# Reordering the Pool engine's first-layer statistics: three scale-and-shift computations, their semaphore targets, and a later slot for one of them

A Trainium2 kernel in raw Bass, reviewed for correctness before it was run.

## The reference

~~~python
import numpy as np
import jax
import jax.numpy as jnp
def _softmax(x, axis=-1):
    return jax.nn.softmax(x, axis=axis)
def _gelu(x):
    return jax.nn.gelu(x, approximate=True)
def _silu(x):
    return jax.nn.silu(x)
def _sigmoid(x):
    return jax.nn.sigmoid(x)
def _layernorm(x, axis=-1, eps=1e-05):
    m = jnp.mean(x, axis=axis, keepdims=True)
    v = jnp.var(x, axis=axis, keepdims=True)
    return (x - m) / jnp.sqrt(v + eps)
def _scatter_add(tgt, idx, src, axis=0):
    return tgt.at[idx].add(src)
def _segment_sum(src, seg, n):
    return jax.ops.segment_sum(src, seg, n)
kernel_name = 'mk_sandwich_d2_jaxref_r8_0720e9'
def setup_inputs(seed: int=0):
    np.random.seed(seed)
    _w = jnp.asarray
    def _L0_attn_setup():
        import jax, jax.numpy as jnp
        import numpy as np
        D_MODEL = 256
        N_HEADS = 16
        D_K = 128
        EPS = 1e-05
        ROPE_BASE = 10000.0
        def rope(x):
            b, s, h, d = x.shape
            d2 = d // 2
            theta = 1.0 / ROPE_BASE ** (jnp.arange(0, d, 2, dtype=jnp.float32) / d)
            pos = jnp.arange(s, dtype=jnp.float32)
            freqs = pos[:, None] * theta[None, :]
            freqs = jnp.concatenate([freqs, freqs], axis=-1)
            cos = jnp.cos(freqs)[None, :, None, :]
            sin = jnp.sin(freqs)[None, :, None, :]
            x_rot = jnp.concatenate([-x[..., d2:], x[..., :d2]], axis=-1)
            return x * cos + x_rot * sin
        key = jax.random.key(seed)
        ks = jax.random.split(key, 10)
        hd = N_HEADS * D_K
        def xavier(k, shape):
            fan_in, fan_out = (shape[1], shape[0])
            lim = np.sqrt(6.0 / (fan_in + fan_out))
            return jax.random.uniform(k, shape, jnp.float32, -lim, lim)
        return {'h': jax.random.normal(ks[0], (2, 256, D_MODEL), jnp.float32), 'wq': xavier(ks[1], (hd, D_MODEL)), 'bq': jnp.zeros((hd,), jnp.float32), 'wk': xavier(ks[2], (hd, D_MODEL)), 'bk': jnp.zeros((hd,), jnp.float32), 'wv': xavier(ks[3], (hd, D_MODEL)), 'bv': jnp.zeros((hd,), jnp.float32), 'wo': xavier(ks[4], (D_MODEL, hd)), 'bo': jnp.zeros((D_MODEL,), jnp.float32), 'ln_g': jnp.ones((D_MODEL,), jnp.float32), 'ln_b': jnp.zeros((D_MODEL,), jnp.float32)}
    _L0_attn_in = _L0_attn_setup()
    def _L0_ffn_setup():
        import jax, jax.numpy as jnp
        import numpy as np
        BLOCK_SIZE = 32
        HIDDEN_SIZE = 256
        MLP_DIM = 2048
        NVFP4_LUT = jnp.array([0.0, 0.5, 1.0, 1.5, 2.0, 3.0, 4.0, 6.0, 0.0, -0.5, -1.0, -1.5, -2.0, -3.0, -4.0, -6.0], dtype=jnp.float32)
        def dequant_nvfp4(W_packed, scales, block=BLOCK_SIZE):
            N = W_packed.shape[0]
            low = W_packed & 15
            high = W_packed >> 4 & 15
            idx = jnp.stack([low, high], axis=-1).reshape(N, -1)
            vals = NVFP4_LUT[idx]
            K = vals.shape[1]
            vals = vals.reshape(N, K // block, block) * scales[:, :, None]
            return vals.reshape(N, K)
        key = jax.random.key(seed)
        ks = jax.random.split(key, 7)
        x = jax.random.normal(ks[0], (4, 32, HIDDEN_SIZE), dtype=jnp.float32)
        gate_W_packed = jax.random.randint(ks[1], (MLP_DIM, HIDDEN_SIZE // 2), 0, 32, dtype=jnp.int32)
        gate_scales = jax.random.uniform(ks[2], (MLP_DIM, HIDDEN_SIZE // BLOCK_SIZE), dtype=jnp.float32) * 0.1 + 0.001
        up_W_packed = jax.random.randint(ks[3], (MLP_DIM, HIDDEN_SIZE // 2), 0, 32, dtype=jnp.int32)
        up_scales = jax.random.uniform(ks[4], (MLP_DIM, HIDDEN_SIZE // BLOCK_SIZE), dtype=jnp.float32) * 0.1 + 0.001
        down_W_packed = jax.random.randint(ks[5], (HIDDEN_SIZE, MLP_DIM // 2), 0, 32, dtype=jnp.int32)
        down_scales = jax.random.uniform(ks[6], (HIDDEN_SIZE, MLP_DIM // BLOCK_SIZE), dtype=jnp.float32) * 0.1 + 0.001
        return {'x': x, 'gate_W_packed': gate_W_packed, 'gate_scales': gate_scales, 'up_W_packed': up_W_packed, 'up_scales': up_scales, 'down_W_packed': down_W_packed, 'down_scales': down_scales}
    _L0_ffn_in = _L0_ffn_setup()
    def _L1_attn_setup():
        import jax, jax.numpy as jnp
        import numpy as np
        B, L, D, H = (4, 512, 256, 16)
        HD = D // H
        EPS = 1e-09
        def phi(x):
            return jax.nn.elu(x) + 1.0
        key = jax.random.key(seed)
        k1, k2, k3 = jax.random.split(key, 3)
        x = jax.random.normal(k1, (B, L, D), dtype=jnp.float32)
        W_qkv = jax.random.normal(k2, (3 * D, D), dtype=jnp.float32) * D ** (-0.5)
        W_out = jax.random.normal(k3, (D, D), dtype=jnp.float32) * D ** (-0.5)
        return {'x': x, 'W_qkv': W_qkv, 'W_out': W_out}
    _L1_attn_in = _L1_attn_setup()
    def _L1_ffn_setup():
        import jax, jax.numpy as jnp
        import numpy as np
        HIDDEN = 256
        INTER = 688
        LUT_SIZE = 16
        def _ghost_linear(x, idx, lut):
            w = lut[idx]
            return jnp.einsum('bsh,oh->bso', x, w)
        key = jax.random.key(seed)
        k_x, k_lut, k_g, k_u, k_d = jax.random.split(key, 5)
        x = jax.random.normal(k_x, (2, 512, HIDDEN), dtype=jnp.float32)
        lut = jax.random.normal(k_lut, (LUT_SIZE,), dtype=jnp.float32) * 0.02
        gate_idx = jax.random.randint(k_g, (INTER, HIDDEN), 0, LUT_SIZE, dtype=jnp.int32)
        up_idx = jax.random.randint(k_u, (INTER, HIDDEN), 0, LUT_SIZE, dtype=jnp.int32)
        down_idx = jax.random.randint(k_d, (HIDDEN, INTER), 0, LUT_SIZE, dtype=jnp.int32)
        return {'x': x, 'lut': lut, 'gate_idx': gate_idx, 'up_idx': up_idx, 'down_idx': down_idx}
    _L1_ffn_in = _L1_ffn_setup()
    _d = {'L0_attn_h': _L0_attn_in['h'], 'L0_attn_wq': _L0_attn_in['wq'], 'L0_attn_bq': _L0_attn_in['bq'], 'L0_attn_wk': _L0_attn_in['wk'], 'L0_attn_bk': _L0_attn_in['bk'], 'L0_attn_wv': _L0_attn_in['wv'], 'L0_attn_bv': _L0_attn_in['bv'], 'L0_attn_wo': _L0_attn_in['wo'], 'L0_attn_bo': _L0_attn_in['bo'], 'L0_attn_ln_g': _L0_attn_in['ln_g'], 'L0_attn_ln_b': _L0_attn_in['ln_b'], 'L0_ffn_gate_W_packed': _L0_ffn_in['gate_W_packed'], 'L0_ffn_gate_scales': _L0_ffn_in['gate_scales'], 'L0_ffn_up_W_packed': _L0_ffn_in['up_W_packed'], 'L0_ffn_up_scales': _L0_ffn_in['up_scales'], 'L0_ffn_down_W_packed': _L0_ffn_in['down_W_packed'], 'L0_ffn_down_scales': _L0_ffn_in['down_scales'], 'L1_attn_W_qkv': _L1_attn_in['W_qkv'], 'L1_attn_W_out': _L1_attn_in['W_out'], 'L1_ffn_lut': _L1_ffn_in['lut'], 'L1_ffn_gate_idx': _L1_ffn_in['gate_idx'], 'L1_ffn_up_idx': _L1_ffn_in['up_idx'], 'L1_ffn_down_idx': _L1_ffn_in['down_idx']}
    _x0 = _d['L0_attn_h']
    _d['L0_attn_h'] = jax.random.normal(jax.random.fold_in(jax.random.key(seed), 1), (2, 512, 256), dtype=_x0.dtype)
    del _x0
    return _d
def reference(L0_attn_h, L0_attn_wq, L0_attn_bq, L0_attn_wk, L0_attn_bk, L0_attn_wv, L0_attn_bv, L0_attn_wo, L0_attn_bo, L0_attn_ln_g, L0_attn_ln_b, L0_ffn_gate_W_packed, L0_ffn_gate_scales, L0_ffn_up_W_packed, L0_ffn_up_scales, L0_ffn_down_W_packed, L0_ffn_down_scales, L1_attn_W_qkv, L1_attn_W_out, L1_ffn_lut, L1_ffn_gate_idx, L1_ffn_up_idx, L1_ffn_down_idx):
    def _L0_attn_ref(h, wq, bq, wk, bk, wv, bv, wo, bo, ln_g, ln_b):
        import jax, jax.numpy as jnp
        import numpy as np
        D_MODEL = 256
        N_HEADS = 16
        D_K = 128
        EPS = 1e-05
        ROPE_BASE = 10000.0
        def rope(x):
            b, s, h, d = x.shape
            d2 = d // 2
            theta = 1.0 / ROPE_BASE ** (jnp.arange(0, d, 2, dtype=jnp.float32) / d)
            pos = jnp.arange(s, dtype=jnp.float32)
            freqs = pos[:, None] * theta[None, :]
            freqs = jnp.concatenate([freqs, freqs], axis=-1)
            cos = jnp.cos(freqs)[None, :, None, :]
            sin = jnp.sin(freqs)[None, :, None, :]
            x_rot = jnp.concatenate([-x[..., d2:], x[..., :d2]], axis=-1)
            return x * cos + x_rot * sin
        residual = h
        mu = jnp.mean(h, axis=-1, keepdims=True)
        var = jnp.mean(jnp.square(h - mu), axis=-1, keepdims=True)
        x = (h - mu) * jax.lax.rsqrt(var + EPS) * ln_g + ln_b
        b, s, _ = x.shape
        q = (x @ wq.T + bq).reshape(b, s, N_HEADS, D_K)
        k = (x @ wk.T + bk).reshape(b, s, N_HEADS, D_K)
        v = (x @ wv.T + bv).reshape(b, s, N_HEADS, D_K)
        q = rope(q)
        k = rope(k)
        scale = 1.0 / np.sqrt(D_K)
        attn = jnp.einsum('bihd,bjhd->bhij', q, k) * scale
        causal = jnp.triu(jnp.ones((s, s), dtype=bool), k=1)
        attn = jnp.where(causal[None, None], -jnp.inf, attn)
        attn = jax.nn.softmax(attn, axis=-1)
        o = jnp.einsum('bhij,bjhd->bihd', attn, v).reshape(b, s, N_HEADS * D_K)
        return o @ wo.T + bo + residual
    def _L0_ffn_ref(x, gate_W_packed, gate_scales, up_W_packed, up_scales, down_W_packed, down_scales):
        import jax, jax.numpy as jnp
        import numpy as np
        BLOCK_SIZE = 32
        HIDDEN_SIZE = 256
        MLP_DIM = 2048
        NVFP4_LUT = jnp.array([0.0, 0.5, 1.0, 1.5, 2.0, 3.0, 4.0, 6.0, 0.0, -0.5, -1.0, -1.5, -2.0, -3.0, -4.0, -6.0], dtype=jnp.float32)
        def dequant_nvfp4(W_packed, scales, block=BLOCK_SIZE):
            N = W_packed.shape[0]
            low = W_packed & 15
            high = W_packed >> 4 & 15
            idx = jnp.stack([low, high], axis=-1).reshape(N, -1)
            vals = NVFP4_LUT[idx]
            K = vals.shape[1]
            vals = vals.reshape(N, K // block, block) * scales[:, :, None]
            return vals.reshape(N, K)
        B, S, H = x.shape
        xt = x.reshape(B * S, H)
        Wg = dequant_nvfp4(gate_W_packed, gate_scales)
        Wu = dequant_nvfp4(up_W_packed, up_scales)
        Wd = dequant_nvfp4(down_W_packed, down_scales)
        gate = jnp.einsum('th,nh->tn', xt, Wg)
        up = jnp.einsum('th,nh->tn', xt, Wu)
        gelu = jnp.tanh(0.7978845608028654 * (gate + 0.044715 * gate ** 3)) * gate * 0.5 + gate * 0.5
        inter = gelu * up
        out = jnp.einsum('tn,hn->th', inter, Wd)
        return out.reshape(B, S, H)
    def _L1_attn_ref(x, W_qkv, W_out):
        import jax, jax.numpy as jnp
        import numpy as np
        B, L, D, H = (4, 512, 256, 16)
        HD = D // H
        EPS = 1e-09
        def phi(x):
            return jax.nn.elu(x) + 1.0
        b, l, d = x.shape
        qkv = x @ W_qkv.T
        q, k, v = jnp.split(qkv, 3, axis=-1)
        q = q.reshape(b, l, H, HD).transpose(0, 2, 1, 3)
        k = k.reshape(b, l, H, HD).transpose(0, 2, 1, 3)
        v = v.reshape(b, l, H, HD).transpose(0, 2, 1, 3)
        q = phi(q)
        k = phi(k)
        kv_cumsum = jnp.cumsum(k * v, axis=2)
        k_cumsum = jnp.cumsum(k, axis=2)
        out = q * kv_cumsum / (q * k_cumsum + EPS)
        out = out.transpose(0, 2, 1, 3).reshape(b, l, d)
        return out @ W_out.T * HD ** (-0.5)
    def _L1_ffn_ref(x, lut, gate_idx, up_idx, down_idx):
        import jax, jax.numpy as jnp
        import numpy as np
        HIDDEN = 256
        INTER = 688
        LUT_SIZE = 16
        def _ghost_linear(x, idx, lut):
            w = lut[idx]
            return jnp.einsum('bsh,oh->bso', x, w)
        gate = _ghost_linear(x, gate_idx, lut)
        up = _ghost_linear(x, up_idx, lut)
        h = jax.nn.silu(gate) * up
        return _ghost_linear(h, down_idx, lut)
    x = L0_attn_h
    x = x + _layernorm(_L0_attn_ref(_layernorm(x, axis=-1), L0_attn_wq, L0_attn_bq, L0_attn_wk, L0_attn_bk, L0_attn_wv, L0_attn_bv, L0_attn_wo, L0_attn_bo, L0_attn_ln_g, L0_attn_ln_b), axis=-1)
    x = x + _layernorm(_L0_ffn_ref(_layernorm(x, axis=-1), L0_ffn_gate_W_packed, L0_ffn_gate_scales, L0_ffn_up_W_packed, L0_ffn_up_scales, L0_ffn_down_W_packed, L0_ffn_down_scales), axis=-1)
    x = x + _layernorm(_L1_attn_ref(_layernorm(x, axis=-1), L1_attn_W_qkv, L1_attn_W_out), axis=-1)
    x = x + _layernorm(_L1_ffn_ref(_layernorm(x, axis=-1), L1_ffn_lut, L1_ffn_gate_idx, L1_ffn_up_idx, L1_ffn_down_idx), axis=-1)
    return x
_drawn_inputs = setup_inputs
def setup_inputs(seed=0):
    import zlib
    import numpy as np
    out = dict(_drawn_inputs(seed))
    spreads = {'L0_attn_bq': (0.0, 0.8),
     'L0_attn_bk': (0.0, 0.8),
     'L0_attn_bv': (0.0, 0.1),
     'L0_attn_bo': (0.0, 0.1),
     'L0_attn_ln_g': (1.0, 0.6),
     'L0_attn_ln_b': (0.0, 0.1)}
    factors = {'L0_attn_wq': 4.982, 'L0_attn_wk': 4.585}
    for name, (base, spread) in spreads.items():
        noise = np.random.default_rng([zlib.crc32(name.encode()), seed]).standard_normal(out[name].shape)
        drawn = base * np.exp(spread * noise) if base else spread * noise
        out[name] = jnp.asarray(drawn.astype(out[name].dtype))
    for name, factor in factors.items():
        out[name] = (out[name] * factor).astype(out[name].dtype)
    return out
~~~

## The kernel before

This version passed the check below.

Parts that the change does not touch are left out, as marked.

~~~python
from contextlib import ExitStack
import concourse.bass as bass
from concourse import mybir
ALU = mybir.AluOpType
ACT = mybir.ActivationFunctionType
AX_X = mybir.AxisListType.X
F32 = mybir.dt.float32
F16 = mybir.dt.float16
BF16 = mybir.dt.bfloat16
FP8 = mybir.dt.float8e4
I32 = mybir.dt.int32
U16 = mybir.dt.uint16
U8 = mybir.dt.uint8
P = 128
B, S, D = 2, 512, 256
TPB = S // P
KC = D // P
HEADS, DK = 16, 128
HD = HEADS * DK
LN_EPS = 1e-5
MASKED = -1e30
X_SCALE = 16.0
W_SCALE = 256.0
P_SCALE = 64.0
UNITS = B * HEADS
TRI = TPB * (TPB + 1) // 2
W_COLS = 1024
W_PIECES = HEADS + 2
GROUP = 6
LATE_LOWS = (4, 5, 7, 8, 10, 11, 13, 14, 16, 18, 20, 21)
LOWS_AT = {**{s: (s + 3,) for s in range(-1, GROUP - 3)}, **{s: (GROUP + i,) for i, s in enumerate(LATE_LOWS)}}
FIRST, OTHER = 1, 0
RESIDUAL_STEPS = (8, 9, 10, 11, 12, 13, 14, 15)
X0_NORM_AT = {6: (FIRST, "xa"), 11: (OTHER, "xa")}
BYTES_AT = (23, 24, 27, 28)
X0_TURN_AT = {0: 0, 1: 1}
LOW_HALVES_AT = {-1: ((), ((0, 1), (2, 0))), 0: (((1, 1),), ((3, 0),)), 1: (((2, 1),), ((4, 0),)), 2: (((3, 1),), ((5, 0),)),
                 3: (((4, 1),), ((5, 1),)), **{s: (((GROUP + i, 0),), ((GROUP + i, 1),)) for i, s in enumerate(LATE_LOWS)}}
LOW_HALVES = ((0, 0), (1, 0)) + tuple(p for parts in LOW_HALVES_AT.values() for part in parts for p in part)
FREED_AT = {1: (2,), 2: (3,), 3: (4,), 4: (5, 6), **{s: (GROUP + i,) for i, s in enumerate(LATE_LOWS) if i}}
DONE = GROUP + HEADS
POWER_AT = (DONE + 3, DONE + 7)
UNPACKED_AT = (DONE + 3, DONE + 7)
MLP = 2048
M_TILES = MLP // P
NIBBLES = 2
Q_BLOCK = 32
Q_ROWS = Q_BLOCK // NIBBLES
Q_COLS = 512
Q_PIECES = 3 * MLP // Q_COLS
UNPACK_AT = {2: 3, 4: 4, 7: 5}
SCALED_AT = {0: 4, 1: 5, 3: 6, 4: 7, 5: 8, 6: 9, 8: 10, 9: 11}
HIGH_AT = {0: 3, 1: 4, 2: 5, 4: 6, 5: 7, 6: 8, 7: 9, 9: 10, 10: 11}
ENTRIES_AT = {4: 0, 6: 2, 8: 4, 11: 6}
FP4_AS_FP8 = 64.0
DW = 1024
FT = D // P
ATT_SCALE = 16.0
CUM_EPS = 1e-9
OUT1_SCALE = (D // 16) ** -0.5
FFN_SCALE = 1 / W_SCALE
ATT1_SCALE = OUT1_SCALE / (ATT_SCALE * W_SCALE)
INTER = 688
I_TILES = -(-INTER // P)
LUT = 16
GU_COLS = KC * 2 * INTER
DOWN_COLS = I_TILES * D
HALF = P // 2
CHUNKS = tuple((c, min(512, GU_COLS - c)) for c in range(0, GU_COLS, 512)) + tuple(
    (GU_COLS + c, 512) for c in range(0, DOWN_COLS, 512))
PAIRS = len(CHUNKS)
LOOKUPS = 2 * PAIRS
HIT_AT = {12: 0, 13: 1, 14: 2, 15: 3, 16: 4, 18: 5, 20: 6, 25: 7, 28: 8}
LOOKED_UP_AT = {14: 0, 15: 1, 16: 2, 17: 3, 18: 4, 19: 5, 24: 6, 31: 7, 32: 8}
CODES_AT = {9: 0, 11: 1, 13: 2, 14: 3, 15: 4, 16: 5, 19: 6, 21: 7, 26: 8}
GATE_PAIRS = -(-GU_COLS // 512)
UNIT = S // 2
A_UNITS = 2 * B
ROWS_OF = ((0, TPB), (TPB, 2 * TPB), (TPB, TPB + 2), (TPB + 2, 2 * TPB))
RUN1, RUN2, RUN3, RUN4 = 0, M_TILES, B * M_TILES, B * M_TILES + I_TILES
RUN2_HALF = M_TILES // 2
RUN4_HALF = I_TILES // 2
EVENTS = ((0, 0, "y"), (0, 0, "x"), (0, 1, "y"), (0, 1, "x"), (1, 0, "y"), (1, 0, "x"), (1, 2, "y"), (1, 2, "x"),
          (2, 0, "y"), (2, 0, "x"), (1, 3, "y"), (1, 3, "x"), (2, 2, "y"), (2, 2, "x"), (2, 3, "y"), (2, 3, "x"),
          (3, 0, "y"), (3, 2, "y"), (3, 3, "y"))
SHIFTED = tuple(e for e in EVENTS if e[:2] in ((0, 0), (0, 1), (1, 0), (1, 2), (2, 0), (2, 2)))
COPIED = ((0, 0), (0, 1), (3, 0))
SUMS = ((0, 0), (0, 1), (1, 3), (3, 0), (2, 3), (3, 2), (3, 3))
ADDS = ((0, 1), (1, 0), (1, 2), (2, 0), (1, 3), (2, 2), (2, 3), (3, 0), (3, 2), (3, 3))
TURNS = ((0, 0), (0, 1), (1, 0), (1, 1))
HALF_TURNS = ((2, 0), (2, 1), (2, 2), (3, 0), (3, 1), (2, 3), (3, 2), (3, 3))
def sandwich(nc, x_in, per_head, bqT, bkT, bvT, bo, gT, bT, ropes, w1T, packed, scales, codes, lut, out):
    with ExitStack() as ctx:
        def sb(name, shape, dt):
            return ctx.enter_context(nc.sbuf_tensor(name, shape, dt))
        def sem(name):
            return ctx.enter_context(nc.semaphore(name))
        bank = [ctx.enter_context(nc.psum_tensor(f"bank{i}", [P, 512], F32)) for i in range(8)]
        acc_bank, row_bank, proj_bank, o_bank = bank[0:2], bank[2:6], bank[6], bank[7]
        S_bank, T_bank = row_bank[0:2], row_bank[2:4]
        x = sb("x", [P, B * TPB, D], F32)
        xa = sb("xa", [P, B * TPB, D], F32)
        nrm = sb("nrm", [P, B * TPB, D], F32)
        stats = sb("stats", [P, B * TPB, 6], F32)
        mv = sb("mv", [P, B * TPB, 2], F32)
        mv0 = sb("mv0", [P, TPB, 2], F32)
        std0 = sb("std0", [P, TPB], F32)
        less_mean0 = sb("less_mean0", [P, B, TPB], F32)
        square0 = sb("square0", [P, TPB], F32)
        var0 = sb("var0", [P, 4, TPB], F32)
        rstd0 = sb("rstd0", [P, 4, TPB], F32)
        shift0 = sb("shift0", [P, 4, TPB], F32)
        eps_twice = sb("eps_twice", [P, 1], F32)
        var_eps = sb("var_eps", [P, B * TPB], F32)
        minus_half = sb("minus_half", [P, B * TPB], F32)
        rstd = sb("rstd", [P, B * TPB], F32)
        shift = sb("shift", [P, B * TPB], F32)
        eps_ln = sb("eps_ln", [P, 1], F32)
        unread = sb("unread", [P, 1], F32)
        xT = sb("xT", [P, 2, S], F32)
        stage = sb("stage", [P, 4, W_COLS], F32)
        xTh = sb("xTh", [P, KC, B * S], F16)
# ... lines 123 to 255 left out
        d_rstd0 = sem("d_rstd0")
        a_mean0 = sem("a_mean0")
        a_square0 = sem("a_square0")
        g_var0 = sem("g_var0")
        g_norm0 = sem("g_norm0")
        g_mean0 = sem("g_mean0")
        d_qkl = sem("d_qkl")
# ... lines 263 to 319 left out
        def event(phase, part, what):
            return EVENTS.index((phase, part, what))
        def rows_of(part):
            return range(*ROWS_OF[part])
        def row_slice(part):
            return slice(*ROWS_OF[part])
        def y_halves(phase, part):
            passes = [e[:2] for e in SHIFTED if e[2] == "y"]
            return sum(len(rows_of(q)) // 2 for _, q in passes[:passes.index((phase, part))])
        def x_pass(phase, part):
            return [e[:2] for e in SHIFTED if e[2] == "x"].index((phase, part))
        def turn_bank(phase, b, c):
            return proj_bank if (phase, b) == (1, 0) else side_bank[c]
        def half_bank(phase, u):
            return side_bank[{(2, 1): 1, (3, 1): 1, (2, 3): 1}.get((phase, u), 0)]
        def half_turn(phase, u):
            return B * len(TURNS) + HALF_TURNS.index((phase, u))
        def qkv_bank(u, i):
            return side_bank[((0, 1, 0), (1, 0, 1), (1, 0, 1), (1, 0, 1))[u][i]]
# ... lines 339 to 353 left out
        STEPS = range(-2, UNITS + 2)
# ... lines 355 to 358 left out
        def halves_done(j, half):
            return LOW_HALVES.index((j, half)) + 1
        def lows_done(j):
            return max(halves_done(j, half) for half in range(2))
        def there(u):
            return 0 <= u < UNITS
        def head(u):
            if u < GROUP:
                return FIRST, u, u % 2
            if u < DONE:
                return OTHER, u - GROUP, u % 2
            return FIRST, u - HEADS, u % 2
        def place(b):
            return (FIRST, OTHER).index(b)
        def is_new(u):
            return u < GROUP or 2 * GROUP <= u < DONE
        @block.sync
        def _(sp):
# ... lines 377 to 389 left out
            def turn(u):
                b, h, p = head(u)
                for q in range(TPB):
                    sp.wait_ge(d_pl, TPB * u + q + 1)
                    if q == 0 and u >= 2:
                        sp.wait_ge(t_pv, u - 1)
                    sp.dma_start_transpose(
                        pT[:, p, 0:q + 1, :, q * P:(q + 1) * P].rearrange("p k i n -> p (k i) n"),
                        row_parts[q].rearrange("p k i n -> p (k i n)")).then_inc(s_pT[q], 16)
            for t in (0, 2):
                row = FIRST * TPB + t
                sp.dma_start(x[:, row, :], x_tok[:, row, :]).then_inc(s_first[t], 16)
            load_w(0)
            sp.dma_start(rope[:, :, :], ropes.rearrange("f p s -> p f s")).then_inc(s_rope, 16)
            for dst, src in ((bias_q, bqT), (bias_k, bkT), (bias_v, bvT)):
                sp.dma_start(dst[:, :], src).then_inc(s_small, 16)
            load_w(1)
            load_x(OTHER)
            load_w(2)
            load_w(3)
            sp.dma_start(bo_row[:, :], bo.partition_broadcast(P)).then_inc(s_bo, 16)
            for s in STEPS:
                if s == UNITS - 1:
                    load_fp4(4)
                    load_fp4(5)
                if s in (-1, 0):
                    load_w(5 + s)
                if there(s):
                    turn(s)
                for j in FREED_AT.get(s, ()):
                    if j + 4 < W_PIECES:
                        load_w(j + 4)
                if s == DONE:
                    sp.dma_start(lut_row[:, :], lut.partition_broadcast(P)).then_inc(s_lut, 16)
                    sp.wait_ge(d_wl, len(LOW_HALVES))
                    for j in range(4):
                        load_fp4(j)
            for j in range(6, Q_PIECES):
                load_fp4(j)
            sp.wait_ge(d_acc, B)
            sp.wait_ge(g_w32, 2 * NIBBLES)
            for s in range(LOOKUPS):
                if s >= 4:
                    sp.wait_ge(a_idx16, s // 2 - 1)
                c0, n, rows, _, _ = lookup(s)
                for h in range(2):
                    sp.dma_start(idx[h * HALF:(h + 1) * HALF, s % 4, 0:n], codes[rows, c0:c0 + n]).then_inc(s_idx[s % 4], 16)
            for part in (0, 2, 3):
                rows = row_slice(part)
                sp.wait_ge(d_x, ADDS.index((3, part)) + 1)
                sp.dma_start(out_tok[:, rows, :], x[:, rows, :]).then_inc(s_out, 16)
            sp.wait_ge(s_out, 16 * 3)
        @block.gpsimd
        def _(pool):
            pool.memset(identf[:, :], 0.0).then_inc(g_const, 1)
            pool.memset(identb[:, :], 0.0).then_inc(g_const, 1)
            pool.memset(maskb[:, :], 0.0).then_inc(g_const, 1)
            pool.memset(eps_ln[:, :], LN_EPS).then_inc(g_const, 1)
            pool.memset(minus_half[:, :], -0.5).then_inc(g_const, 1)
            pool.memset(zerob[:, :], 0.0).then_inc(g_const, 1)
            pool.memset(eps_twice[:, :], LN_EPS ** 2).then_inc(g_const, 1)
            pool.wait_ge(g_const, 7)
            for m in (identf, identb):
                pool.affine_select(out=m[:, :], in_=m[:, :], compare_op=ALU.not_equal, fill=1.0, base=0,
                                   pattern=[[-1, P]], channel_multiplier=1).then_inc(g_ident, 1)
            pool.affine_select(out=maskb[:, :], in_=maskb[:, :], compare_op=ALU.is_ge, fill=MASKED, base=0,
                               pattern=[[-1, P]], channel_multiplier=1).then_inc(g_ident, 1)
            pool.wait_ge(g_ident, 3)
            pool.tensor_tensor(twice[:, :], identf[:, 0:HALF], identf[:, HALF:P], ALU.add).then_inc(g_twice, 1)
            def residual(i):
                b = (FIRST, OTHER)[i // TPB]
                t = b * TPB + i % TPB
                pool.wait_ge(s_bo, 16)
                pool.wait_ge(a_xa, place(b) + 1)
                pool.wait_ge(d_part, 1)
                pool.tensor_tensor(xa[:, t, :], xa[:, t, :], bo_row[:, :], ALU.add).then_inc(g_res, 1)
            def rotate(u):
                b, h, p = head(u)
                low, high = slice(0, HALF), slice(HALF, P)
                cos_a, sin_a, cos_b, sin_b = (turned[:, p, i, :] for i in range(4))
                pool.wait_ge(d_rope, 2 * u + 2)
                if u > 1:
                    pool.wait_ge(g_qkl, 2 * u - 2)
                else:
                    pool.wait_ge(d_qkl, 2)
                    pool.wait_ge(g_norm0, 3)
                if u - 2 in RESIDUAL_STEPS:
                    pool.wait_ge(g_res, RESIDUAL_STEPS.index(u - 2) + 1)
                for w, part in enumerate((low, high)):
                    pool.tensor_tensor(rr[low, w, :], cos_a[part], sin_b[part], ALU.subtract)
                    pool.tensor_tensor(rr[high, w, :], cos_b[part], sin_a[part], ALU.add).then_inc(g_rot, 1)
            def low_qk(u):
                b, h, p = head(u)
                pool.wait_ge(g_rot, rotations(u, 1))
                for w in range(2):
                    pool.wait_ge(a_qkh, 2 * u + w + 1)
                    pool.tensor_tensor(qkl[:, p, w, :], rr[:, w, :], qkh[:, p, w, :], ALU.subtract).then_inc(g_qkl, 1)
            def norm0(i, b, var, scale, eps):
                n = 2 * (0, 0, 1, 2)[i]
                pool.tensor_scalar(var0[:, i, :], var, scale, eps, ALU.mult, ALU.add).then_inc(g_var0, 1)
                pool.wait_ge(g_var0, n + 1)
                pool.tensor_tensor(rstd0[:, i, :], var0[:, i, :], minus_half[:, 0:TPB], ALU.pow).then_inc(g_var0, 1)
                pool.wait_ge(g_var0, n + 2)
                pool.tensor_tensor(shift0[:, i, :], less_mean0[:, b, :], rstd0[:, i, :], ALU.mult).then_inc(g_norm0, 1)
            def norms0():
                pool.wait_ge(a_square0, 1)
                pool.wait_ge(a_mean0, 1)
                norm0(1, OTHER, square0[:, :], (1.0 + LN_EPS) / D, LN_EPS ** 2)
                norm0(2 + OTHER, OTHER, square0[:, :], 1.0 / D, LN_EPS)
                pool.wait_ge(d_var0, 1)
                pool.tensor_scalar(less_mean0[:, FIRST, :], mv0[:, :, 0], -1.0, None, ALU.mult).then_inc(g_mean0, 1)
                pool.wait_ge(g_mean0, 1)
                norm0(2 + FIRST, FIRST, mv0[:, :, 1], 1.0, LN_EPS)
            def step(s):
                if s == -1:
                    norms0()
                if there(s + 1) and s >= 0:
                    rotate(s + 1)
                    low_qk(s + 1)
                if s in RESIDUAL_STEPS:
                    residual(RESIDUAL_STEPS.index(s))
            def scaled(j):
                pool.wait_ge(d_bits, 2 * (j // 2) + 2)
                if j >= 3:
                    pool.wait_ge(d_fl, j - 2)
                for c in range(NIBBLES):
                    code = bits_of(j // 2)[:, c, j % 2, :].bitcast(FP8)
                    pool.tensor_tensor(w32[j % 3][:, c, :], code, scl[:, j % 4, :], ALU.mult).then_inc(g_w32, 1)
            def low_inter(n, rows=P):
                pool.wait_ge(a_ih, n + 1)
                pool.tensor_tensor(il[n % 2][0:rows, :], inter[0:rows, n % 2, :], ih[n % 2][0:rows, :],
                                   ALU.subtract).then_inc(g_il, 1)
            def weights_of(u):
                rows = phi[u % 2][:, 1, :]
                pool.wait_ge(d_ksum, u + 1)
                pool.wait_ge(d_phi, 2 * u + 2)
                if u:
                    pool.wait_ge(d_att, u)
                pool.tensor_tensor(den, rows, k_sum, ALU.mult).then_inc(g_den, 1)
                pool.wait_ge(d_cum, u + 1)
                pool.tensor_tensor(num, rows, kv_sum, ALU.mult).then_inc(g_num, 1)
            def rstd_of(phase, part, what):
                n, rows = event(phase, part, what), row_slice(part)
                scale = 1.0 if what == "x" or (phase, part) in COPIED else ATT1_SCALE if phase == 2 else FFN_SCALE
                pool.wait_ge(d_var, n + 1)
                pool.tensor_scalar(var_eps[:, rows], mv[:, rows, 1], LN_EPS / scale ** 2, None, ALU.add).then_inc(g_var, 1)
                pool.wait_ge(g_var, n + 1)
                pool.tensor_tensor(rstd[:, rows], var_eps[:, rows], minus_half[:, rows], ALU.pow).then_inc(g_rstd, 1)
                pool.wait_ge(g_rstd, n + 1)
            def low_att(u):
                pool.wait_ge(a_atth, u + 1)
                if u >= 2:
                    pool.wait_ge(t_out1, u - 1)
                pool.tensor_tensor(attl[u % 2], att, atth[u % 2], ALU.subtract).then_inc(g_attl, 1)
            for s in STEPS:
                step(s)
                if s in POWER_AT:
                    rstd_of(0, 0, "yx"[POWER_AT.index(s)])
            pool.wait_ge(g_qkl, 2 * (UNITS - 1))
            for j in range(4):
                scaled(j)
            for m in range(M_TILES):
                low_inter(m)
                if m == 2:
                    rstd_of(0, 1, "y")
                if m == 7:
                    rstd_of(0, 1, "x")
                if m in SCALED_AT:
                    scaled(SCALED_AT[m])
            for m in range(M_TILES):
                low_inter(RUN2 + m)
                if m == 0:
                    rstd_of(1, 0, "y")
                if m == 1:
                    rstd_of(1, 0, "x")
                if m == 5:
                    weights_of(0)
                if m == 7:
                    low_att(0)
                    weights_of(1)
                if m == 8:
                    rstd_of(1, 2, "y")
                    low_att(1)
                if m == 9:
                    rstd_of(1, 2, "x")
                if m == 10:
                    rstd_of(2, 0, "y")
                if m == 11:
                    rstd_of(2, 0, "x")
                if m == 14:
                    weights_of(2)
            for m in range(I_TILES):
                if m == 0:
                    low_att(2)
                low_inter(RUN3 + m, i_rows(m))
                if m == 0:
                    rstd_of(1, 3, "y")
                    rstd_of(1, 3, "x")
                if m == 1:
                    rstd_of(2, 2, "y")
                if m == 2:
                    rstd_of(2, 2, "x")
                if m == 3:
                    weights_of(3)
                if m == 5:
                    low_att(3)
            for m in range(I_TILES):
                low_inter(RUN4 + m)
                if m == 0:
                    rstd_of(2, 3, "y")
                    rstd_of(2, 3, "x")
                if m == 3:
                    rstd_of(3, 0, "y")
                if m == 4:
                    rstd_of(3, 2, "y")
            rstd_of(3, 3, "y")
        @block.scalar
        def _(act):
            for t in (1, 3):
                row = FIRST * TPB + t
                act.dma_start(x[:, row, :], x_tok[:, row, :]).then_inc(s_first[t], 16)
            for dst, src in ((ln_g, gT), (ln_b, bT)):
                act.dma_start(dst[:, :], src).then_inc(s_ln, 16)
            act.wait_ge(g_const, 7)
            def first_std0():
                act.wait_ge(d_var0, 1)
                act.activation(std0[:, :], mv0[:, :, 1], ACT.Sqrt, bias=eps_twice[:, 0:1], scale=1.0 + LN_EPS).then_inc(a_std0, 1)
            def other_spread0():
                tiles = range(OTHER * TPB, (OTHER + 1) * TPB)
                act.wait_ge(s_x[OTHER], 16)
                for t in tiles:
                    last = act.activation(xa[:, t, :], x[:, t, :], ACT.Identity, scale=-1.0 / D,
                                          accum_out=less_mean0[:, OTHER, t % TPB:t % TPB + 1])
                last.then_inc(a_mean0, 1)
                act.wait_ge(a_mean0, 1)
                for t in tiles:
                    last = act.activation(xa[:, t, :], x[:, t, :], ACT.Square, bias=less_mean0[:, OTHER, t % TPB:t % TPB + 1],
                                          accum_out=square0[:, t % TPB:t % TPB + 1])
                last.then_inc(a_square0, 1)
            def normal_x0(b, what):
                i = 1 if what == "nrm" else 2 + b
                dst, done = (nrm, a_nrm0) if what == "nrm" else (xa, a_xa)
                act.wait_ge(g_norm0, (1, 2, 3)[i - 1])
                for t in range(TPB):
                    last = act.activation(dst[:, b * TPB + t, :], x[:, b * TPB + t, :], ACT.Identity,
                                          scale=rstd0[:, i, t:t + 1], bias=shift0[:, i, t:t + 1])
                last.then_inc(done, 1)
            def normal(part, dst, src):
                return [act.activation(dst[i], src[i], ACT.Identity, scale=rstd[:, t:t + 1], bias=shift[:, t:t + 1])
                        for i, t in enumerate(rows_of(part))]
            def sums_of(phase, part):
                if (phase, part) in COPIED:
                    return [nrm[:, t, :] for t in rows_of(part)]
                if phase == 2:
                    return [side_bank[t // 2 % 2][:, t % 2 * D:t % 2 * D + D] for t in rows_of(part)]
                return [acc_bank[t // 2 % 2][:, t % 2 * D:t % 2 * D + D] for t in rows_of(part)]
            def normal_y(phase, part):
                act.wait_ge(d_shift, SHIFTED.index((phase, part, "y")) + 1)
                for i, last in enumerate(normal(part, [nrm[:, t, :] for t in rows_of(part)], sums_of(phase, part))):
                    if i % 2:
                        last.then_inc(a_y, 1)
            def normal_x(phase, part):
                act.wait_ge(d_shift, SHIFTED.index((phase, part, "x")) + 1)
                normal(part, [nrm[:, t, :] for t in rows_of(part)], [x[:, t, :] for t in rows_of(part)])[-1].then_inc(a_nrm, 1)
            def high_xT0(b, cs=range(KC)):
                for c in cs:
                    act.wait_ge(d_xT, place(b) * KC + c + 1)
                    act.activation(xTh[:, c, b * S:(b + 1) * S], xT[:, c, :], ACT.Copy).then_inc(a_xTh, 1)
            def high_w(j):
                act.wait_ge(s_w[j % 4], 16 * (j // 4 + 1))
                act.activation(w_high(j), stage[:, j % 4, :], ACT.Copy, scale=W_SCALE).then_inc(a_wh, 1)
            def table(func):
                act.activation(unread[:, :], eps_ln[:, :], func)
            table(ACT.Sqrt)
            first_std0()
            high_w(0)
            high_xT0(FIRST)
            high_w(1)
            other_spread0()
            def exp(u, q):
                b, h, p = head(u)
                row = row_bank[q][:, 0:(q + 1) * P]
                act.wait_ge(d_max, TPB * u + q + 1)
                act.activation(row, row, ACT.Exp, bias=nmax[:, p, q:q + 1],
                               accum_out=psum_row[:, p, q:q + 1]).then_inc(a_exp, 1)
            def high_p(u, q):
                b, h, p = head(u)
                if q == 0:
                    act.wait_ge(d_rinv, u + 1)
                    act.activation(rscaled[:, p, :], rinv[:, p, :], ACT.Copy, scale=P_SCALE).then_inc(a_rinv, 1)
                    act.wait_ge(a_rinv, u + 1)
                if u:
                    act.wait_ge(s_pT[q], 16 * u)
                act.activation(row_parts[q][:, :, 0, :], row_bank[q][:, 0:(q + 1) * P].rearrange("p (k n) -> p k n", n=P),
                               ACT.Copy, scale=rscaled[:, p, q:q + 1]).then_inc(a_ph, 1)
            def high_qk(u, w):
                b, h, p = head(u)
                if u == 0:
                    act.wait_ge(d_rot, w + 1)
                else:
                    act.wait_ge(g_rot, rotations(u, w))
                if u >= 2:
                    act.wait_ge(t_S, TPB * (u - 1))
                act.activation(qkh[:, p, w, :], rr[:, w, :], ACT.Copy).then_inc(a_qkh, 1)
            def high_v(u):
                b, h, p = head(u)
                act.wait_ge(t_v, u + 1)
                act.activation(vh[:, p, :], o_bank[:, :], ACT.Copy, scale=1 / (X_SCALE * W_SCALE)).then_inc(a_vh, 1)
            def high_o(u):
                b, h, p = head(u)
                act.wait_ge(t_pv, u + 1)
                if u >= 2:
                    act.wait_ge(t_op, u - 1)
                act.activation(oh[:, p, :], o_bank[:, :], ACT.Identity, bias=bias_v[:, h:h + 1]).then_inc(a_oh, 1)
            def step(s):
                if there(s - 2):
                    high_o(s - 2)
                if there(s):
                    for q in range(TPB):
                        exp(s, q)
                if there(s + 1):
                    high_qk(s + 1, 0)
                if there(s):
                    high_v(s)
                    for q in range(TPB):
                        if s == 0 and q == 2:
                            high_qk(s + 1, 1)
                        high_p(s, q)
                if there(s + 1) and s:
                    high_qk(s + 1, 1)
                if s == -1:
                    high_w(2)
                    table(ACT.Exp)
                    normal_x0(OTHER, "nrm")
                    high_w(3)
                if s >= 0:
# ... lines 726 to 729 left out
                if s in X0_TURN_AT:
                    high_xT0(OTHER, (X0_TURN_AT[s],))
                if s == DONE + 4:
                    normal_y(0, 0)
# ... lines 734 to 749 left out
            def high_xT(phase, b, cs=range(KC)):
                for c in cs:
                    act.wait_ge(t_xT, TURNS.index((phase, b)) * KC + c + 1)
                    act.activation(xTh[:, c, b * S:(b + 1) * S], turn_bank(phase, b, c)[:, :], ACT.Copy, scale=X_SCALE).then_inc(a_xTh, 1)
            def high_half(phase, u):
# ... lines 755 to 799 left out
            for s in STEPS:
# ... lines 801 to 803 left out
                if s in BYTES_AT:
                    to_bytes(BYTES_AT.index(s))
                if s == UNITS - 1:
                    high_xT(1, 0, (0,))
# ... lines 808 to 897 left out
        def _(dve):
# ... lines 899 to 930 left out
            def first_spread0():
                for t in range(TPB):
                    dve.wait_ge(s_first[t], 16)
                    last = dve.bn_stats(stats[:, FIRST * TPB + t, :], x[:, FIRST * TPB + t, :])
                last.then_inc(d_bn0, 1)
                dve.wait_ge(d_bn0, 1)
                for t in range(TPB):
                    last = dve.bn_aggr(mv0[:, t, :], stats[:, FIRST * TPB + t, :])
                last.then_inc(d_var0, 1)
            def first_norm():
# ... lines 941 to 943 left out
                for t in range(TPB):
                    row = FIRST * TPB + t
                    last = dve.tensor_scalar(nrm[:, row, :], x[:, row, :], mv0[:, t, 0:1], rstd0[:, 0, t:t + 1],
                                             ALU.subtract, ALU.mult)
                last.then_inc(d_nrm0, 1)
            def turned_x0(b, cs=range(KC)):
                for c in cs:
                    dve.wait_ge(t_xT, place(b) * KC + c + 1)
                    dve.tensor_scalar(xT[:, c, :], (acc_bank if b == OTHER else T_bank)[c][:, :], ln_g[:, c:c + 1], ln_b[:, c:c + 1],
                                      ALU.mult, ALU.add).then_inc(d_xT, 1)
            def low_xT0(b, cs=range(KC)):
# ... lines 955 to 972 left out
            dve.wait_ge(d_vec, 2)
            turned_x0(FIRST)
            low_xT0(FIRST)
            dve.wait_ge(s_small, 16 * 3)
            for v, scale in ((bias_v, P_SCALE), (bias_q, X_SCALE * W_SCALE), (bias_k, X_SCALE * W_SCALE)):
# ... lines 978 to 1045 left out
            def step(s):
# ... lines 1047 to 1071 left out
                if s in X0_TURN_AT:
                    turned_x0(OTHER, (X0_TURN_AT[s],))
                if s - 1 in X0_TURN_AT:
                    low_xT0(OTHER, (X0_TURN_AT[s - 1],))
                prepare(s, 1)
                if s == GROUP + 1:
                    dve.wait_ge(t_op, GROUP)
                    dve.wait_ge(a_xa, place(FIRST) + 1)
                    for t in rows_of(FIRST):
                        last = dve.scalar_tensor_tensor(out=xa[:, t, :], in0=row_tile(acc_bank, t), scalar=1 / (P_SCALE * W_SCALE),
                                                        in1=xa[:, t, :], op0=ALU.mult, op1=ALU.add)
# ... lines 1083 to 1103 left out
            def take_sums(phase, part, scale):
# ... lines 1105 to 1110 left out
                last.then_inc(d_acc, 1)
                dve.wait_ge(d_acc, SUMS.index((phase, part)) + 1)
            def joined(phase, part):
                rows = row_slice(part)
                dve.tensor_tensor(x[:, rows, :], x[:, rows, :], nrm[:, rows, :], ALU.add).then_inc(d_x, 1)
            def add(phase, part):
# ... lines 1117 to 1120 left out
                else:
                    normalised(part, row_tiles(nrm, part), block_out(phase, part)).then_inc(d_acc, 1)
                    dve.wait_ge(d_acc, SUMS.index((phase, part)) + 1)
                joined(phase, part)
            def added(phase, part):
                dve.wait_ge(a_y, y_halves(phase, part) + len(rows_of(part)) // 2)
                joined(phase, part)
            def spread_of_x(phase, part):
                dve.wait_ge(d_x, ADDS.index((phase, part)) + 1)
                spread_of(phase, part, "x", row_tiles(x, part))
            def norm(phase, part):
                dve.wait_ge(g_rstd, event(phase, part, "x") + 1)
                normalised(part, row_tiles(nrm, part), row_tiles(x, part)).then_inc(d_nrm, 1)
            def attention_sums(b):
                dve.wait_ge(t_op, UNITS if b == FIRST else DONE)
                dve.wait_ge(g_res, B * TPB)
                take_sums(0, b, 1 / (P_SCALE * W_SCALE))
# ... lines 1138 to 1142 left out
            def low_xT(phase, b, cs=range(KC)):
                for c in cs:
                    dve.wait_ge(a_xTh, TURNS.index((phase, b)) * KC + c + 1)
                    dve.scalar_tensor_tensor(out=xTl[:, c, b * S:(b + 1) * S], in0=turn_bank(phase, b, c)[:, :], scalar=X_SCALE,
                                             in1=xTh[:, c, b * S:(b + 1) * S],
# ... lines 1148 to 1388 left out
        def _(pe):
# ... lines 1390 to 1395 left out
            def turn_norm0(b, cs=range(KC)):
                if b == OTHER:
                    pe.wait_ge(a_nrm0, 1)
                else:
                    pe.wait_ge(d_nrm0, 1)
                for c in cs:
                    for t in range(TPB):
                        last = pe.transpose((acc_bank if b == OTHER else T_bank)[c][:, t * P:(t + 1) * P], nrm[:, b * TPB + t, c * P:(c + 1) * P],
                                            identf[:, :])
                    last.then_inc(t_xT, 1)
# ... lines 1406 to 1409 left out
            keep_warm(4)
            turn_norm0(FIRST)
            keep_warm(1)
            def scores(u, q):
# ... lines 1414 to 1479 left out
            def step(s):
# ... lines 1481 to 1487 left out
                if s == 0:
                    turn_norm0(OTHER)
                if s == GROUP + 2:
                    pe.wait_ge(d_part, 1)
# ... lines 1492 to 1496 left out
                if s == UNITS:
                    pe.wait_ge(d_xTl, TURNS.index((1, 0)) * KC + 1)
                    turn_norm(1, 0, even_odd, (1,))
                if s == UNITS + 1:
# ... lines 1501 to 1503 left out
                if s == UNITS:
                    pe.wait_ge(d_pl, TPB * UNITS)
                    pe.wait_ge(d_xTl, (TURNS.index((1, 0)) + 1) * KC)
                    gate_up(0, fp4_weights(0), whole, beside_first, 0, (0,))
                if there(s + 2):
# ... lines 1509 to 1708 left out
            for m in range(M_TILES):
                if m:
                    gate_up(RUN1 + m, fp4_weights(0), whole, beside_first, 2 * m)
                if m == 1:
                    pe.wait_ge(d_acc, SUMS.index((0, 1)) + 1)
                if m:
                    down(RUN1 + m - 1, fp4_weights(0), whole)
# ... lines 1716 to 1725 left out
            for m in range(I_TILES):
                gate_up(RUN3 + m, table_weights(0), i_rows, beside_third, 2 * m)
                if m == 1:
                    pe.wait_ge(a_y, y_halves(1, 2) + 1)
                    pe.wait_ge(d_acc, SUMS.index((1, 3)) + 1)
                down(RUN3 + m - 1, table_weights(0) if m else fp4_weights(1), i_rows if m else whole)
            turned_half(3, 2)
            for m in range(I_TILES):
# ... lines 1734 to 1736 left out
                if m == 1:
                    pe.wait_ge(d_acc, SUMS.index((3, 0)) + 1)
                down(RUN4 + m - 1, table_weights(m > 0), i_rows)
            last_down(RUN4 + I_TILES - 1, table_weights(1))
def kernel(**inputs):
# ... lines 1742 to 1783 left out
    args = [nc.dram_tensor(k, v.shape, mybir.dt.from_np(v.dtype), kind="ExternalInput").ap() for k, v in arrays.items()]
    args.append(nc.dram_tensor("out", (B, S, D), F32, kind="ExternalOutput").ap())
# ... lines 1786 to 1788 left out
~~~

## The change

The Pool engine computes three pairs of per-row scale and shift for the first normalisations of the input. The change starts with the FIRST batch, whose statistics come early from the Vector engine, and then does the OTHER batch's "nrm" pair as soon as the Scalar engine's sums arrive. The OTHER batch's "xa" pair is not needed until step 11, so it moves out of the start-up path to step 2. A tuple `NORM0_ORDER` now gives both the `g_var0` targets in `norm0` and the `g_norm0` targets in `normal_x0`.

~~~diff
--- before.py
+++ after.py
@@ -33,8 +33,9 @@
 RESIDUAL_STEPS = (8, 9, 10, 11, 12, 13, 14, 15)
 X0_NORM_AT = {6: (FIRST, "xa"), 11: (OTHER, "xa")}
 BYTES_AT = (23, 24, 27, 28)
 X0_TURN_AT = {0: 0, 1: 1}
+NORM0_ORDER = (2 + FIRST, 1, 2 + OTHER)
 LOW_HALVES_AT = {-1: ((), ((0, 1), (2, 0))), 0: (((1, 1),), ((3, 0),)), 1: (((2, 1),), ((4, 0),)), 2: (((3, 1),), ((5, 0),)),
                  3: (((4, 1),), ((5, 1),)), **{s: (((GROUP + i, 0),), ((GROUP + i, 1),)) for i, s in enumerate(LATE_LOWS)}}
 LOW_HALVES = ((0, 0), (1, 0)) + tuple(p for parts in LOW_HALVES_AT.values() for part in parts for p in part)
 FREED_AT = {1: (2,), 2: (3,), 3: (4,), 4: (5, 6), **{s: (GROUP + i,) for i, s in enumerate(LATE_LOWS) if i}}
@@ -471,9 +472,9 @@
                 if u > 1:
                     pool.wait_ge(g_qkl, 2 * u - 2)
                 else:
                     pool.wait_ge(d_qkl, 2)
-                    pool.wait_ge(g_norm0, 3)
+                    pool.wait_ge(g_norm0, 2)
                 if u - 2 in RESIDUAL_STEPS:
                     pool.wait_ge(g_res, RESIDUAL_STEPS.index(u - 2) + 1)
                 for w, part in enumerate((low, high)):
                     pool.tensor_tensor(rr[low, w, :], cos_a[part], sin_b[part], ALU.subtract)
@@ -484,26 +485,28 @@
                 for w in range(2):
                     pool.wait_ge(a_qkh, 2 * u + w + 1)
                     pool.tensor_tensor(qkl[:, p, w, :], rr[:, w, :], qkh[:, p, w, :], ALU.subtract).then_inc(g_qkl, 1)
             def norm0(i, b, var, scale, eps):
-                n = 2 * (0, 0, 1, 2)[i]
+                n = 2 * NORM0_ORDER.index(i)
                 pool.tensor_scalar(var0[:, i, :], var, scale, eps, ALU.mult, ALU.add).then_inc(g_var0, 1)
                 pool.wait_ge(g_var0, n + 1)
                 pool.tensor_tensor(rstd0[:, i, :], var0[:, i, :], minus_half[:, 0:TPB], ALU.pow).then_inc(g_var0, 1)
                 pool.wait_ge(g_var0, n + 2)
                 pool.tensor_tensor(shift0[:, i, :], less_mean0[:, b, :], rstd0[:, i, :], ALU.mult).then_inc(g_norm0, 1)
             def norms0():
-                pool.wait_ge(a_square0, 1)
-                pool.wait_ge(a_mean0, 1)
-                norm0(1, OTHER, square0[:, :], (1.0 + LN_EPS) / D, LN_EPS ** 2)
-                norm0(2 + OTHER, OTHER, square0[:, :], 1.0 / D, LN_EPS)
                 pool.wait_ge(d_var0, 1)
                 pool.tensor_scalar(less_mean0[:, FIRST, :], mv0[:, :, 0], -1.0, None, ALU.mult).then_inc(g_mean0, 1)
                 pool.wait_ge(g_mean0, 1)
                 norm0(2 + FIRST, FIRST, mv0[:, :, 1], 1.0, LN_EPS)
+                pool.wait_ge(a_mean0, 1)
+                pool.wait_ge(a_square0, 1)
+                norm0(1, OTHER, square0[:, :], (1.0 + LN_EPS) / D, LN_EPS ** 2)
             def step(s):
                 if s == -1:
                     norms0()
+                if s == 2:
+                    norm0(2 + OTHER, OTHER, square0[:, :], 1.0 / D, LN_EPS)
+                    pool.wait_ge(g_norm0, 3)
                 if there(s + 1) and s >= 0:
                     rotate(s + 1)
                     low_qk(s + 1)
                 if s in RESIDUAL_STEPS:
@@ -628,9 +631,9 @@
                 last.then_inc(a_square0, 1)
             def normal_x0(b, what):
                 i = 1 if what == "nrm" else 2 + b
                 dst, done = (nrm, a_nrm0) if what == "nrm" else (xa, a_xa)
-                act.wait_ge(g_norm0, (1, 2, 3)[i - 1])
+                act.wait_ge(g_norm0, NORM0_ORDER.index(i) + 1)
                 for t in range(TPB):
                     last = act.activation(dst[:, b * TPB + t, :], x[:, b * TPB + t, :], ACT.Identity,
                                           scale=rstd0[:, i, t:t + 1], bias=shift0[:, i, t:t + 1])
                 last.then_inc(done, 1)
~~~

## The check

The check is the build for the chip, then a run in the instruction-level simulator with its race detector on. The run must end, and the outputs must be finite and agree with the reference within bounds. The ways it can end:

A. it passes
B. a data race: two accesses to the same memory (SBUF, PSUM or DRAM) that nothing orders, a PSUM bank conflict among them
C. a semaphore race: a wait that different increments can meet, or an increment or clear that is not ordered with a wait and can change what the wait sees
D. deadlock or hang: instructions wait on each other for ever, whether the build finds the cycle, the simulator stops, or the run times out
E. NaN or inf turns up in an output or on the way
F. wrong values: finite, but they differ from the reference by more than the check allows
G. a read of memory that was never written or still holds another tile's data, or an access out of bounds
H. the build refuses the kernel: no space, an operand or instruction that the hardware rules do not allow, or a check of the builder such as low-precision accumulation
I. the chip stops the program with an error

## The review, before the run

**Order and counts.** `FIRST, OTHER = 1, 0`, so `NORM0_ORDER = (2 + FIRST, 1, 2 + OTHER)` is (3, 1, 2). Pool's program order is `norm0(3)`, then `norm0(1)` in `norms0()` at s = -1, then `norm0(2)` at s = 2. The tuple matches that order.

`n = 2 * NORM0_ORDER.index(i)` gives 0, 2 and 4. The waits on `g_var0` are therefore 1 and 2, then 3 and 4, then 5 and 6. Each call increments `g_var0` exactly twice, so every wait names the instruction just before it. `g_norm0` becomes 1 after pair 3, 2 after pair 1 and 3 after pair 2.

**Consumers of `g_norm0`.** `normal_x0` waits for `NORM0_ORDER.index(i) + 1`.
- `normal_x0(OTHER, "nrm")` at s = -1 has i = 1 and waits for 2.
- `normal_x0(FIRST, "xa")` at s = 6 has i = 3 and waits for 1, which the Scalar engine has already passed.
- `normal_x0(OTHER, "xa")` at s = 11 has i = 2 and waits for 3.

Each target covers the rows of `rstd0` and `shift0` that the call reads. All increments come from Pool in program order, as before, so no wait can be met by a foreign increment.

**Deadlock.** Pool at s = -1 first needs `d_var0`, which the Vector engine raises after the `s_first` loads alone. It then needs `a_mean0` and `a_square0`, which `other_spread0()` raises before the Scalar engine enters its step loop. The Scalar engine's wait for 2 at s = -1 depends only on these. At s = 0, `rotate(1)` waits for `g_norm0` 2, already issued by Pool. Keeping 3 there would have hung, since the third increment now comes at s = 2; the wait was lowered. The block at s = 2 contains only Pool's own waits, so it cannot close a cycle.

**Data read late by `norm0(2)`.** It reads `square0` and `less_mean0[:, OTHER, :]`. Pool waited for both `a_mean0` and `a_square0` in `norms0()`, and the visible code writes these only in `other_spread0`. `minus_half` is covered by Pool's `g_const` 7.

**New overlaps.** This place deserves the least trust, because the old order put Pool's writes behind `a_square0` and so behind much Vector and Scalar work.
- Pool now writes `less_mean0[:, FIRST, :]` (elements 4–7) while the Scalar engine may write or read `less_mean0[:, OTHER, ...]` (elements 0–3). The bytes are disjoint.
- Pool writes row 3 of `rstd0` while the Vector engine may use row 0 in `first_norm`. These are also disjoint. The Vector write of row 0 lies in omitted lines, but its reader takes `rstd0[:, 0, t:t + 1]`.
- At s = 2 Pool writes row 2 of `var0`, `rstd0` and `shift0`, while the Scalar engine can read only rows 1 or 3.
- `mv0` is read earlier, but only after `d_var0`.

**Pool after Pool.** Inside `norm0` each dependent instruction waits on `g_var0`, and `less_mean0[:, FIRST]` is followed by `wait_ge(g_mean0, 1)`. The last shift is awaited before rotation resumes: 2 before `rotate(1)`, and `pool.wait_ge(g_norm0, 3)` before `rotate(3)`. `rr` and `qkl` keep their own `g_qkl` waits.

**Scratch use of `xa`.** `other_spread0` writes the OTHER rows as throwaway output, and `normal_x0(OTHER, "xa")` rewrites them. The Scalar engine's wait for 2 still follows Pool's wait on `a_square0`, so the two writes stay ordered. `residual` still waits on `a_xa`, with FIRST before OTHER.

**Numerics.** The arguments of the three `norm0` calls are unchanged: `(1.0 + LN_EPS) / D` with `LN_EPS ** 2`, `1.0 / D` with `LN_EPS`, and 1.0 with `LN_EPS`. Every row 1–3 is written before its reader, so there is no uninitialised read. No new shape, dtype or allocation appears.

**Remaining doubt.** An omitted line might wait on `g_norm0` with an old number. The visible waiters are all updated.

Chances: A 93%, B 2%, C 1.5%, D 1.5%, E 0.3%, F 1%, G 0.4%, H 0.2%, I 0.1%.

Forecast: A

## The result

The version passed the check. It also gave the right result on a Trainium2 chip.

## An earlier try

An earlier version of this change failed with a data race:

~~~text
RaceCondition: Serialization hazard (Pool instruction with Q7 core 4 writing SBUF partitions 64-79 then Pool instruction with Q7 core 0 writing SBUF partitions 64-79): the earlier instruction is Pool instruction #38 and engine Pool is only synchronized with Pool instructions through #37 when the current instruction issues; two Q7 cores both reading, or both writing, the same 16 SBUF partitions at the same time can corrupt data and hang the Pool engine (seen on trn2 hardware). Make the Pool engine wait for the earlier instruction's completion before it issues the current one.
Earlier instruction:
I-534 :  PL TensorTensor wait:S[g_var0]>=6 out=[dt.float32@shift0_set+8:[[16, 128], [1, 4]]] in=[dt.float32@less_mean0_set:[[8, 128], [1, 4]], dt.float32@rstd0_set+8:[[16, 128], [1, 4]]] op=AluOpType.mult  update:S[g_norm0]++1
Current instruction:
I-538 :  PL TensorTensor out=[dt.float32@rr_set+65536:[[1024, 64], [1, 512]]] in=[dt.float32@turned_set+3072:[[4096, 64], [1, 512]], dt.float32@turned_set+2560:[[4096, 64], [1, 512]]] op=AluOpType.add  update:S[g_rot]++1
~~~

From that version to this one:

~~~diff
--- before.py
+++ after.py
@@ -499,18 +499,19 @@
                 norm0(2 + FIRST, FIRST, mv0[:, :, 1], 1.0, LN_EPS)
                 pool.wait_ge(a_mean0, 1)
                 pool.wait_ge(a_square0, 1)
                 norm0(1, OTHER, square0[:, :], (1.0 + LN_EPS) / D, LN_EPS ** 2)
             def step(s):
                 if s == -1:
                     norms0()
                 if s == 2:
                     norm0(2 + OTHER, OTHER, square0[:, :], 1.0 / D, LN_EPS)
+                    pool.wait_ge(g_norm0, 3)
                 if there(s + 1) and s >= 0:
                     rotate(s + 1)
                     low_qk(s + 1)
                 if s in RESIDUAL_STEPS:
                     residual(RESIDUAL_STEPS.index(s))
             def scaled(j):
                 pool.wait_ge(d_bits, 2 * (j // 2) + 2)
                 if j >= 3:
                     pool.wait_ge(d_fl, j - 2)
~~~

## Which parts matter

Each of these was run through the same check:

- the change without its part at lines 475 to 475 (from `pool.wait_ge(g_norm0, 3)`) of the kernel before: deadlocked ("DeadlockException: Deadlock detected! / simulate(): machine quiescent with 27 timeline(s) still parked — deadlock: /   core 0 I-1209: parked on SemWait { wait: SyncWait { sync_type: semaphore, id: 216, ant_name: Some("g_rot"), wait_mode: sem_ge_imm, wait_value: Some(1), wait_reg: None }, receive_overhead_ns: 8 }")
- the change without its part at lines 495 to 498 (from `pool.wait_ge(a_square0, 1)`) of the kernel before: deadlocked ("DeadlockException: Deadlock detected! / simulate(): machine quiescent with 61 timeline(s) still parked — deadlock: /   core 0 I-1206: parked on SemWait { wait: SyncWait { sync_type: semaphore, id: 179, ant_name: Some("g_norm0"), wait_mode: sem_ge_imm, wait_value: Some(2), wait_reg: None }, receive_overhead_ns: 8 }")
- the change without its part at lines 506 to 632 (from `if there(s + 1) and s >= 0:`) of the kernel before: failed with a data race ("RaceCondition: Single-core race (core 0) / READ(shift0) without proper synchronization with prior op WRITE(shift0) which is Pool instruction #23, but this READ is only synchronized with Pool instructions through #20. / Prior Instruction I-506 :  PL TensorTensor wait:S[g_var0]>=4 out=[dt.float32@shift0_set+4:[[16, 128], [1, 4]]] in=[dt.float32@less_mean0_set:[[8, 128], [1, 4]], dt.float32@rstd0_set+4:[[16, 128], [1, 4]]] op=AluOpType.mult  update:S[g_norm0]++1")

## Why

**What orders the counts.** Pool issues pair 3 (`norm0(2 + FIRST, ...)`), then pair 1, both in `norms0()` at s = -1. Pair 2 follows at s = 2. `NORM0_ORDER = (2 + FIRST, 1, 2 + OTHER)` is (3, 1, 2), which is the same order. The waits on `g_var0` are therefore 1 and 2, 3 and 4, 5 and 6, and `g_norm0` reaches 1, 2 and 3. In the code shown, only Pool raises either semaphore.

**Order and tuple must agree.** One run kept the old lines 495 to 498, so Pool began `norms0()` with `norm0(1, ...)`.
- Holder: the first instruction of that call raises `g_var0` to 1, and Pool then waits for n + 1 = 3. Only Pool's own later instructions could supply that, so `g_norm0` stays 0.
- Waiter: the message shows a wait for `g_norm0` 2. That matches `normal_x0(OTHER, "nrm")` in the Scalar engine's step -1. Pool's own wait for 2 lies later than the point where Pool is stuck.

**The wait in `rotate`.** In Pool's program `rotate(1)` is issued at s = 0, before `norm0(2 + OTHER, ...)` at s = 2. With the old `pool.wait_ge(g_norm0, 3)` kept, Pool waited at s = 0 for its own instruction two steps later. The run deadlocked. The message names a wait for `g_rot` 1, and the first `g_rot` increment lies behind Pool's stuck wait. The message does not name the engine; the Scalar engine's `high_qk(1, 0)` does wait on `g_rot`.

**The reader's target.** `act.wait_ge(g_norm0, NORM0_ORDER.index(i) + 1)` gives 2 for i = 1. The run without lines 506 to 632 kept `(1, 2, 3)[i - 1]`, which gives 1, a value now met by pair 3 alone. The tool reported a read of `shift0` without proper synchronization with the write that waits for `g_var0` 4 at `shift0_set+4`. Only pair 1 has n + 2 = 4, and offset 4 is row 1.

**Pool after Pool at s = 2.** The lack of a wait here decided the earlier try. Its last `norm0` instruction (waits for `g_var0` 6, writes `shift0_set+8`, so pair 2, row 2) was not awaited before rotation resumed.
- `rr[high, w, :]` with `part` = `low` reads partitions 0–63 and writes 64–127. The message has core 0 writing partitions 64–79 there, while core 4 may still be writing the same partitions of `shift0`.
- The two tensors share no bytes. The hazard is two Q7 cores writing one group of 16 partitions.
- The `g_var0` waits inside `norm0` order everything except its last instruction, and `rotate(3)` waits for `g_qkl` 4, which says nothing of `g_norm0`.
- `pool.wait_ge(g_norm0, 3)` closes this. It cannot hang, because the instruction it waits for is just before it.

At s = 0 the wait for 2 in `rotate` does the same for pair 1's last write. `residual` follows the same pattern through `g_res`.

**Late inputs.** Pair 2 reads `square0` and `less_mean0[:, OTHER, :]` at s = 2. Pool's waits on `a_mean0` and `a_square0` at s = -1 still cover them.

**What is not settled.** The third run left out both the block at s = 2 and the new reader target, so it shows only the failure that came first. Leaving out the s = 2 block alone was not run. No timing is shown, so the gain from the new order is open. The earlier try was not shown on a chip.

## On a chip

This version also gave the right result on a Trainium2 chip, so the pass is not left to the simulator alone, though one reported result does not prove every timing. The GPSIMD Engine Reference page of the Trainium skill says that a Pool instruction is no barrier between the Q7 cores and that a read of another core's partitions can be stale on silicon. The write-against-write hazard of the earlier try rests on the tool message.

## The review in hindsight

The forecast was right. The counting of `NORM0_ORDER` against the `g_var0` and `g_norm0` waits decided it. "Keeping 3 there would have hung" is exactly what the run without that part showed, and the target of 2 for i = 1 is the one whose absence raced.

One real flaw lies in where the doubt was put. "This place deserves the least trust" was said of Pool's writes to disjoint rows beside the Vector and Scalar engines, and no run broke there. The thin place was Pool against itself at s = 2. The review did quote the right line: "`pool.wait_ge(g_norm0, 3)` before `rotate(3)`". It gave no reason why that wait is needed, although `rotate(3)` reads nothing that `norm0` writes. The code and the tool message show the reason: `rr[high, 0, :]` is partitions 64–127, and core 0 writes 64–79 there, where core 4 may still be writing `shift0`.

## What to carry to other kernels

When Pool work is moved between Pool instructions in which a different Q7 core reads, or writes, the same 16 partitions, check the waits on both sides of it, even if no tensor is shared: that Pool waits for the moved instructions before the next such instruction, and that earlier such instructions are awaited before the moved ones. The earlier try failed on disjoint tensors in the same 16 partitions. When the order of increments on a counting semaphore changes, recompute every wait on it. A target left too low raced here; one left too high, or placed before the engine's own increment, deadlocked.
